# A change to a kernel

A Trainium2 kernel in Tile. Each change is traced through the code before it is run; then its result is given, and at the end why.

## The inputs

From the reference program:

~~~python
kernel_name = 'mk_adaln_d2_jaxref_r4_a226e6'
~~~

The reference program's inputs, by name, type and shape:

~~~text
L0_attn_x: float32 [8, 1024, 256]
L0_attn_W_query: float32 [256, 256]
L0_attn_W_key: float32 [256, 256]
L0_attn_W_value: float32 [256, 256]
L0_attn_W_proj: float32 [256, 256]
L0_attn_b_proj: float32 [256]
L0_ffn_W_r: float32 [256, 256]
L0_ffn_W_k: float32 [256, 256]
L0_ffn_W_v: float32 [256, 256]
L0_ffn_mu_r: float32 [256]
L0_ffn_mu_k: float32 [256]
L0_c: float32 [8, 256]
L0_wmod: float32 [256, 1536]
L1_attn_Wq: float32 [256, 256]
L1_attn_Wk: float32 [256, 256]
L1_attn_Wv: float32 [256, 256]
L1_attn_Wo: float32 [256, 256]
L1_ffn_W: float32 [256, 256]
L1_ffn_b: float32 [256]
L1_ffn_lora_down: float32 [4, 100]
L1_ffn_lora_up: float32 [50, 4]
L1_ffn_down_aux: float32 [100, 256]
L1_ffn_up_aux: float32 [256, 50]
L1_c: float32 [8, 256]
L1_wmod: float32 [256, 1536]
~~~

## The kernel

This version passes the check below. Lines that stand in the diff are not repeated here, as marked.

~~~python
# ... lines 1 to 4 stand in the diff
from concourse import mybir
from concourse._compat import with_exitstack
from concourse.masks import make_identity
F32 = mybir.dt.float32
F32R = mybir.dt.float32r
BF16 = mybir.dt.bfloat16
AF = mybir.ActivationFunctionType
ALU = mybir.AluOpType
B, T, D, H, DH = 8, 1024, 256, 16, 16
P = 128
# ... lines 15 to 30 stand in the diff
POSTB = (4.1, 5.3), (5.3, 6.6)
POSTL = 2.65, 3.9
@with_exitstack
def kernel_body(
    ctx: ExitStack,
    tc: tile.TileContext,
    x_in,
    wq0, wk0, wv0, wp0, bp0,
    wr0, wkf0, wvf0, mur0, muk0,
    ct0, wmod0,
    wq1, wk1, wv1, wo1,
    wf1, bf1, ldT, luT, daux, uauxT,
    ct1, wmod1,
    rows, rope,
    out,
# ... lines 46 to 52 stand in the diff
    ps = ctx.enter_context(tc.tile_pool(name="ps", bufs=1, space=bass.MemoryType.PSUM))
    dp = ctx.enter_context(tc.tile_pool(name="dp", bufs=1, space=bass.MemoryType.DRAM))
    def pa(name):
        return ps.tile([P, 512], F32, tag="pa", name=name, bufs=PAB)
    def small(name):
        return sp.tile([P, D], F32, tag="small", name=name, bufs=2)
    ident = cp.tile([P, P], F32, tag="ident", name="ident")
    make_identity(nc, ident)
    mask = cp.tile([P, 512], BF16, tag="mask", name="mask")
    POOL.memset(mask, 0.0)
    POOL.affine_select(mask[:, 512 - P :], mask[:, 512 - P :], [[-1, P]], ALU.is_ge, NBIG,
                       base=0, channel_multiplier=1)
    pw = cp.tile([P, 4], F32, tag="pw", name="pw")
    POOL.memset(pw, -0.5)
    NROW = 64
    scr = {(l, i, n): dp.tile([4, 2, NROW, 2, T], F32R, tag=f"scr{n}{l}{i}", name=f"scr{n}{l}{i}")
           for l in range(2) for i in range(2) for n in "qk"}
    def init_rows(l, i, c):
        tok = slice(c * 512, (c + 1) * 512)
        for n in "qk":
            POOL.dma_start(scr[l, i, n][:, :, 0:16, :, tok], rows[l, "qk".index(n), ..., tok])
    qt = [cp.tile([P, 2, 2, 512], F32R, tag=f"qt{i}", name=f"qt{i}") for i in range(NQ)]
    kh = [cp.tile([P, 2, 512], F32R, tag=f"kh{i}", name=f"kh{i}") for i in range(NK)]
    vt = [cp.tile([P, NB, 288], F32, tag=f"vt{i}", name=f"vt{i}") for i in range(2)]
    def init_q(i, eng):
        for e in range(2):
            eng.memset(qt[i][64 * (1 - e) : 64 * (2 - e), e].bitcast(F32), 0.0)
    def init_v(i):
        POOL.memset(vt[i][:, :, H * VW :], 0.0)
        POOL.memset(vt[i][:, :, 0 : H * VW].rearrange("p j (h w) -> p j h w", w=VW)[:, :, :, 16:17], 1.0)
    x1 = [dp.tile([T, D], F32, tag=f"x1_{b}", name=f"x1_{b}") for b in range(B)]
    modT, gates, silu = {}, {}, {}
    def mod_start(l, ct):
        c = cp.tile([P, 2, B], F32, tag=f"mod_c{l}", name=f"mod_c{l}")
        SP.dma_start(c, ct.rearrange("(k p) b -> p k b", p=P))
        e = cp.tile([P, 2, B], F32, tag=f"mod_e{l}", name=f"mod_e{l}")
        ACT.activation(e, c, AF.Exp, scale=-1.0)
        DVE.tensor_scalar(e, e, 1.0, None, ALU.add)
        DVE.reciprocal(e, e)
        DVE.tensor_tensor(c, c, e, ALU.mult)
# ... lines 93 to 102 stand in the diff
            for f in range(2):
                for k in range(2):
                    PE.matmul(p[:, f * B : (f + 1) * B], w[:, k, f * P : (f + 1) * P], s[:, k, :],
                              start=(k == 0), stop=(k == 1))
            DVE.tensor_scalar(m[:, fslot[ch], :, :], p[:, 0 : 2 * B].rearrange("p (f b) -> p f b", f=2),
                              1.0 if ch in (1, 4) else 0.0, None, ALU.add)
        else:
            for k in range(2):
                PE.matmul(p[:B, :D], s[:, k, :], w[:, k, :], start=(k == 0), stop=(k == 1))
            g = small(f"gate{l}_{ch}")[:B]
            DVE.tensor_copy(g, p[:B, :D])
            a = small(f"gabs{l}_{ch}")[:B]
            DVE.scalar_tensor_tensor(a, g, -1.0, g, ALU.mult, ALU.max)
            DVE.tensor_scalar(a, a, 0.25, None, ALU.max)
            DVE.tensor_scalar(g, g, 0.0, 2.0, ALU.is_ge, ALU.mult)
            DVE.scalar_tensor_tensor(g, g, 1.0, a, ALU.subtract, ALU.mult)
            SP.dma_start(gates[l][:, 0 if ch == 2 else 1, :], g)
    mu = cp.tile([P, 2, 2], F32, tag="mu", name="mu")
    SP.dma_start(mu[:, 0, :], mur0.rearrange("(k p) -> p k", p=P))
    SP.dma_start(mu[:, 1, :], muk0.rearrange("(k p) -> p k", p=P))
    def split(dst, src):
        DVE.tensor_copy(dst[:, 0], src)
        POOL.tensor_tensor(dst[:, 1], src, dst[:, 0].bitcast(F32), ALU.subtract)
    def weight(w, tag, name):
        raw = sp.tile([P, 2, D], F32, tag="wst", name=f"raw_{name}")
        SP.dma_start(raw, w.rearrange("(k p) n -> p k n", p=P))
        hl = wp.tile([P, 2, 2, D], F32R, tag=tag, name=f"w_{name}", bufs=1)
        split(hl, raw)
        return hl
    def gated(raw_src, g_bc, tag, name, scale=None):
        raw = sp.tile([P, 2, D], F32, tag="wst", name=f"rawg_{name}")
        SP.dma_start(raw, raw_src.rearrange("(k p) n -> p k n", p=P))
        wg = sp.tile([P, 2, D], F32, tag="wst", name=f"wg_{name}")
        gb = g_bc.unsqueeze(1).broadcast_to((P, 2, D))
        if scale is None:
            POOL.tensor_tensor(wg, raw, gb, ALU.mult)
        else:
            DVE.scalar_tensor_tensor(wg, raw, scale, gb, ALU.mult, ALU.mult)
        hl = wp.tile([P, 2, 2, D], F32R, tag=tag, name=f"wgs_{name}", bufs=1)
        split(hl, wg)
        return hl
    W = {}
    TERMS = ((0, 0), (0, 1), (1, 0))
    def layer_weights(l):
        if l == 0:
            W["q"], W["k"], W["v"] = (weight(w, t, f"{t}0") for w, t in ((wq0, "wq"), (wk0, "wk"), (wv0, "wv")))
        else:
            W["q"], W["k"], W["v"] = (weight(w, t, f"{t}1") for w, t in ((wq1, "wq"), (wk1, "wk"), (wv1, "wv")))
    def ffn_weights():
        W["r"], W["kf"] = weight(wr0, "wr", "r0"), weight(wkf0, "wkf", "kf0")
    wtot = dp.tile([D, D], F32, tag="wtot", name="wtot")
    def lora_weight():
        ld = small("ld")
# ... lines 156 to 167 stand in the diff
        DVE.tensor_copy(t2[:50, :], p2[:50, :D])
        ua = small("ua")
# ... lines 170 to 175 stand in the diff
        DVE.tensor_tensor(wt, wt, p3.rearrange("p (k n) -> p k n", k=2), ALU.add)
        SP.dma_start(wtot.rearrange("(k p) n -> p k n", p=P), wt)
    bias_bc = {}
    def bias_load(l, src):
        t = cp.tile([P, D], F32, tag=f"bias{l}", name=f"bias{l}")
        SP.dma_start(t, src.partition_broadcast(P))
        bias_bc[l] = t
    def layernorm_T(l, which, b, xt, name, ys):
        st = sp.tile([P, 4, 6], F32, tag="st", name=f"st_{name}")
        mv = sp.tile([P, 4, 2], F32, tag="mv", name=f"mv_{name}")
        for j in range(4):
            DVE.bn_stats(st[:, j, :], xt[:, j, :])
            DVE.bn_aggr(mv[:, j, :], st[:, j, :])
        rs = sp.tile([P, 4], F32, tag="rs", name=f"rs_{name}")
        DVE.tensor_scalar(rs, mv[:, :, 1], 1e-5, None, ALU.add)
        POOL.tensor_tensor(rs, rs, pw, ALU.pow)
        nb = sp.tile([P, 4], F32, tag="nb", name=f"nb_{name}")
        DVE.scalar_tensor_tensor(nb, mv[:, :, 0], -1.0, rs, ALU.mult, ALU.mult)
# ... lines 194 to 204 stand in the diff
    def split_T(ys, name):
        hl = []
        for k in range(2):
            h = sp.tile([P, 512], F32R, tag="h2", name=f"h_{name}_{k}", bufs=HB)
            DVE.tensor_copy(h, ys[k])
            lo = sp.tile([P, 512], F32R, tag="l2", name=f"l_{name}_{k}", bufs=HB)
            POOL.tensor_tensor(lo, ys[k], h.bitcast(F32), ALU.subtract)
            hl.append((h, lo))
        return hl
    def ytile(name):
        return sp.tile([P, 512], F32, tag="y2", name=name, bufs=YB)
    def proj_T(p, w, hl, m):
        n = 0
        for k in range(2):
# ... lines 219 to 230 stand in the diff
        xt = sp.tile([P, 4, D], F32, tag="x", name=name, bufs=XB)
        SP.dma_start(xt, src_x(l, b)[c * 512 : (c + 1) * 512, :].rearrange("(j p) d -> p j d", p=P))
        return xt
    def pre(u, c):
        l, b = divmod(u, B)
        if b == 0 and c == 0 and u != first:
            layer_weights(l)
        V = vt[u % 2]
        if True:
            tok = slice(c * 512, (c + 1) * 512)
            xt = load_x(l, b, c, f"xa_{u}_{c}")
# ... lines 242 to 255 stand in the diff
                        raw = ytile(f"raw{n}_{u}_{c}_{m}")
                        ACT.copy(raw, p)
                        DVE.tensor_copy(h, raw)
                        POOL.tensor_tensor(lo, raw, h.bitcast(F32), ALU.subtract)
                    else:
                        sw = ytile(f"sw{n}_{u}_{c}_{m}")
                        DVE.stream_shuffle(sw, p, SWAP)
                        t1 = ytile(f"rt{n}_{u}_{c}_{m}")
                        DVE.tensor_tensor(t1, p, cs[:, 0, :], ALU.mult)
                        POOL.tensor_tensor(sw, sw, cs[:, 1, :], ALU.mult)
                        POOL.tensor_tensor(t1, t1, sw, ALU.add)
                        ACT.copy(h, t1)
                        POOL.tensor_tensor(lo, t1, h.bitcast(F32), ALU.subtract)
                    dst = scr[l, u % 2, n].rearrange("g e r m t -> (g e) r m t")
# ... lines 270 to 279 stand in the diff
                    p.rearrange("p (j h w) -> p j h w", j=2, w=DH),
                )
    QK, NINIT = {}, [0]
    def load_qk(u, c, g, qi, kis):
        Q, K = qt[qi], [kh[i] for i, _ in kis]
        QK[u, c, g] = Q, K
        if NINIT[0] == qi:
            init_q(qi, POOL)
            NINIT[0] += 1
        sq, sk = scr[u // B, u % 2, "q"], scr[u // B, u % 2, "k"]
        for e in range(2):
            SP.dma_start(Q[64 * e : 64 * e + 64, e].bitcast(F32), sq[g, e, :, :, c * 512 : (c + 1) * 512].bitcast(F32))
        for i in range(c + 1):
            if kis[i][1]:
                SP.dma_start(K[i].bitcast(F32),
                             sk[g].rearrange("e r p t -> (e r) p t")[:, :, i * 512 : (i + 1) * 512].bitcast(F32))
        yield 1
    def rowmax(u, c, g):
        Q, K = QK[u, c, g]
        yield 1
        mx = sp.tile([P, 2, 2, 4], F32, tag="mx", name=f"mx_{u}_{g}_{c}")
        if c == 1:
            ml = sp.tile([P, 2, 2, 4], F32, tag="mlo", name=f"mlo_{u}_{g}")
        for p in range(2):
            for i in range(4):
                for hf in range(c + 1):
                    w = 512 if hf < c else P * (i + 1)
# ... lines 307 to 322 stand in the diff
        DVE.tensor_copy(mt, pt[:16, :P])
        for e in range(2):
# ... lines 325 to 331 stand in the diff
        Q, K = QK[u, c, g]
# ... lines 333 to 339 stand in the diff
                PE.matmul(pv[32 * i4 : 32 * i4 + 32, off:512], V[:, j, VW * h : VW * h + 32],
                          pt[:, i4, 0 : 512 - off], start=(j == 0), stop=(j == 4 * c + 3))
            if j == 4 * c + 3:
# ... lines 343 to 376 stand in the diff
        rdr = dp.tile([16, 512], F32, tag="rdr", name=f"rdr_{u}_{c}", bufs=3)
        rec = sp.tile([64, P], F32, tag="rec", name=f"rec_{u}_{c}")
        SP.dma_start(rec, CTX[u][c].rearrange("g (i r) (a f) -> (g i) r a f", r=32, f=P)[:, 16])
        DVE.reciprocal(rec, rec)
        SP.dma_start(rdr.rearrange("h (a f) -> (h a) f", f=P), rec)
        if c == 0:
            g_bc = sp.tile([P, 2, D], F32, tag="gbc", name=f"gbc_{u}", bufs=1)
            SP.dma_start(g_bc, gates[l][b].partition_broadcast(P))
            if l == 0:
                wo = gated(wp0, g_bc[:, 0], "wo", f"p_{u}")
                wf = gated(wvf0, g_bc[:, 1], "wf", f"v_{u}", scale=0.5)
            else:
                wo = gated(wo1, g_bc[:, 0], "wo", f"o_{u}")
                wf = gated(wtot, g_bc[:, 1], "wf", f"f_{u}")
            bb = sp.tile([P, D], F32, tag="bb", name=f"bb_{u}")
            POOL.tensor_tensor(bb, bias_bc[l], g_bc[:, l], ALU.mult)
            WG[u] = wo, wf, bb
        wo, wf, bb = WG[u]
        if True:
            ctx_n = []
            for p in range(2):
                cx = ytile(f"cx_{u}_{c}_{p}")
                SP.dma_start(cx, CTX[u][c].rearrange("g (e p r) t -> p (g e) r t", p=2, r=32)[p, :, 0:DH])
                rb = ytile(f"rb_{u}_{c}_{p}")
                SP.dma_start(rb, rdr.rearrange("(g e p) t -> p (g e) t", g=4, e=2)[p]
                             .rearrange("h (o t) -> h o t", o=1).broadcast_to((8, DH, 512)))
# ... lines 403 to 416 stand in the diff
            yield from layernorm_T(l, 1, b, xt, f"f_{u}_{c}", ys)
            if l == 0:
                new = sp.tile([P, 2, 1], F32, tag="carry", name=f"carry_{u}_{c}")
                for k in range(2):
                    ACT.copy(new[:, k, :], ys[k][:, 511:512])
                ds_ = []
                for k in range(2):
                    d = ytile(f"d_{u}_{c}_{k}")
                    DVE.tensor_tensor(d[:, 1:512], ys[k][:, 1:512], ys[k][:, 0:511], ALU.subtract)
                    if c == 0:
                        DVE.tensor_copy(d[:, 0:1], ys[k][:, 0:1])
                    else:
                        DVE.tensor_tensor(d[:, 0:1], ys[k][:, 0:1], CARRY[u][:, k, :], ALU.subtract)
# ... lines 430 to 436 stand in the diff
                        lo = sp.tile([P, 512], F32R, tag="l2", name=f"ml_{u}_{c}_{s_}_{k}", bufs=HB)
                        t = ds_[k] if s_ == 1 else ytile(f"mx_{u}_{c}_{k}")
                        DVE.scalar_tensor_tensor(t, ds_[k], mum1[:, s_, k : k + 1], ys[k], ALU.mult, ALU.add)
# ... lines 440 to 469 stand in the diff
                    POOL.tensor_tensor(xs, xs, ss, ALU.add)
                SP.dma_start(x1[b][c * 512 : (c + 1) * 512, :].rearrange("(j p) d -> p j d", p=P), xt)
# ... lines 472 to 482 stand in the diff
    SWAP = [(i // 16) * 16 + (i % 16 + 8) % 16 for i in range(32)]
    seq = list(range(2 * B)) if units is None else units
    first = seq[0]
    mum1 = cp.tile([P, 2, 2], F32, tag="mum1", name="mum1")
    def run(gen):
        n = 0
        for _ in gen:
            n += 1
        return n
    def chain(*gens):
        for g_ in gens:
            if g_ is not None:
# ... lines 495 to 547 stand in the diff
            tasks += [(u, c, g) for c in range(2) for g in range(4)]
        else:
            tasks += [(u, c, g) for g in range(4) for c in range(2)]
# ... lines 551 to 557 stand in the diff
        kis = []
        for half in range(c + 1):
            if half == 0 and c == 1 and tasks[n - 1] == (u, 0, g):
                kis.append((last, False))
            else:
                kis.append((nk % NK, True))
                nk += 1
        last = kis[0][0]
# ... lines 566 to 586 stand in the diff
            t0, t1 = POST[c]
# ... lines 588 to 610 stand in the diff
    sl = (2.0 ** (-8.0 * np.arange(1, H + 1, dtype=np.float32) / np.float32(H))).astype(np.float32)
    m, ex = np.frexp(sl.astype(np.float64))
    hi = np.ldexp(np.round(m * 4096.0) / 4096.0, ex)
    lo = sl.astype(np.float64) - hi
    pos = np.arange(T, dtype=np.float64)
    a = np.zeros((2, 2, 4, 2, 16, 2, T), np.float64)
    a[:, 1, :, :, 0] = 1.0
    for g in range(4):
        for e in range(2):
            for p in range(2):
                h = 8 * p + 2 * g + e
                for r, s in ((1, hi[h]), (3, lo[h])):
                    a[0, 0, g, e, r, p] = s
                    a[0, 0, g, e, r + 1, p] = -pos
                    a[0, 1, g, e, r, p] = pos
                    a[0, 1, g, e, r + 1, p] = s
    return a.astype(np.float32)
def _rope():
    inv = (np.float32(1.0) / np.float32(10000.0) ** (np.arange(0, DH, 2, dtype=np.float32) / np.float32(DH))).astype(np.float32)
    fr = np.outer(np.arange(T, dtype=np.float32), inv).astype(np.float32)
    emb = np.concatenate([fr, fr], axis=-1)
    cos, sin = np.cos(emb).T, np.sin(emb).T
    sin = sin * np.where(np.arange(DH) < DH // 2, -1.0, 1.0)[:, None]
    return np.ascontiguousarray(np.stack([np.tile(cos, (8, 1)), np.tile(sin, (8, 1))]).astype(np.float32))
def _consts():
    return ("rows", _rows()), ("rope", _rope())
_INS = [
    ("x_in", "L0_attn_x", False),
    ("wq0", "L0_attn_W_query", False), ("wk0", "L0_attn_W_key", False), ("wv0", "L0_attn_W_value", False),
    ("wp0", "L0_attn_W_proj", False), ("bp0", "L0_attn_b_proj", False),
    ("wr0", "L0_ffn_W_r", True), ("wkf0", "L0_ffn_W_k", True), ("wvf0", "L0_ffn_W_v", True),
    ("mur0", "L0_ffn_mu_r", False), ("muk0", "L0_ffn_mu_k", False),
    ("ct0", "L0_c", True), ("wmod0", "L0_wmod", False),
    ("wq1", "L1_attn_Wq", True), ("wk1", "L1_attn_Wk", True), ("wv1", "L1_attn_Wv", True), ("wo1", "L1_attn_Wo", True),
    ("wf1", "L1_ffn_W", True), ("bf1", "L1_ffn_b", False),
    ("ldT", "L1_ffn_lora_down", True), ("luT", "L1_ffn_lora_up", True),
    ("daux", "L1_ffn_down_aux", False), ("uauxT", "L1_ffn_up_aux", True),
    ("ct1", "L1_c", True), ("wmod1", "L1_wmod", False),
]
def kernel(**inputs):
    import concourse.bacc as bacc
    from concourse.bass_utils import run_bass_kernel_spmd
    nc = bacc.Bacc("TRN2", target_bir_lowering=False, num_devices=1)
    arrays, args = {}, []
    for arg, name, flip in _INS:
        a = np.asarray(inputs[name])
        a = np.ascontiguousarray(a.T if flip else a)
        arrays[f"in_{arg}_dram"] = a
        args.append(nc.dram_tensor(f"in_{arg}_dram", a.shape, mybir.dt.from_np(a.dtype), kind="ExternalInput").ap())
    for arg, a in _consts():
        arrays[f"in_{arg}_dram"] = a
        args.append(nc.dram_tensor(f"in_{arg}_dram", a.shape, F32, kind="ExternalInput").ap())
    args.append(nc.dram_tensor("out_0_dram", (B, T, D), F32, kind="ExternalOutput").ap())
    with tile.TileContext(nc, schedule_with_timeline_sim=True) as tc:
        kernel_body(tc, *args)
    r = run_bass_kernel_spmd(nc, [arrays], core_ids=[0])
    return r.results[0]["out_0_dram"]
~~~

## The check

Each version is built for the chip and then run in the instruction-level simulator with its race detector on. The run must end, and the outputs must be finite and agree with the reference within bounds. A version can fail by a data race, a semaphore race, a deadlock, NaN or inf, wrong values, a read of memory that it has not written, or a refusal by the build. The simulator fills memory that was never written with NaN and refuses most reads of bytes that still belong to an earlier tile. Tile gives a tile its slot at its first write; tiles of one tag take their slots in the order in which the code first writes them, while other ready work may be reordered; a deadlock over slots is found when the kernel is built. The race detector takes semaphore waits and drains, with what follows from them, as order. Queue order serves between TensorE's matmuls and transposes, except in the row-tile case below; on another engine it does not order a compute instruction's write after an earlier compute instruction's read, whatever the distance. It also counts as data races, when nothing orders them, two engines on one PSUM bank and 32-partition quadrant, reads included; two matmuls from different row tiles of one tiling mode into one bank and quadrant; and two Pool instructions in which different Q7 cores both read or both write the same 16 partitions, the cores being counted from each operand's start partition. A wait on an engine's compute instruction covers its earlier compute instructions. Most reads of SBUF or PSUM bytes last written under another tensor's name are refused, padding included.

## Change 1, to the kernel above

~~~diff
--- before.py
+++ after.py
@@ -1,4 +1,6 @@
+import heapq
 from contextlib import ExitStack
+from functools import partial
 import numpy as np
 import concourse.bass as bass
 import concourse.tile as tile
@@ -15,16 +17,11 @@
 NB = T // P
 NBIG = -3.0e38
 VW = 17
-GW = 4752.0
-HB, YB, PTB, LAG, PAB, SMB, STB = 4, 6, 3, 1, 2, 3, 2
+HB, YB, PTB, LAG, PAB, SMB, STB, XB = 4, 6, 3, 1, 2, 3, 2, 3
 NQ, NK = 4, 6
-AD = 1
-W0 = 1.5
-XB = 3
-NPRE, NPOST = 7.5, (9.5, 5.5)
-DBG = True
-JT = 0
-LEAD, PF, PINM, PINS = 1.0, 0.2, False, True
+CHAIN, DBG, JT = True, True, 0
+W0, WA, WB, WK, WP, WS, WF = 1.5, 1.2, 1.2, 0.8, 1.0, 1.0, 1.0
+LEAD, PF, MD = 1.0, 0.2, 2000
 PRE = (-0.5, 1.1), (1.1, 2.7)
 PRE_FIRST = 0.5
 POST = (4.1, 6.1), (6.1, 8.1)
@@ -46,7 +43,23 @@
     units=None,
 ):
     nc = tc.nc
-    PE, ACT, DVE, POOL, SP = nc.tensor, nc.scalar, nc.vector, nc.gpsimd, nc.sync
+    ACT, DVE, POOL, SP = nc.scalar, nc.vector, nc.gpsimd, nc.sync
+    class Ordered:
+        last = None
+        def chain(self, ins):
+            if CHAIN and self.last is not None:
+                tc.add_manual_dep(
+                    ins.ins, self.last.ins.name,
+                    mybir.DependencyInfo(mybir.DependencyClass.NoSync, mybir.DependencyReason.DATA),
+                    reason="order",
+                )
+            self.last = ins
+            return ins
+        def matmul(self, *args, **kw):
+            return self.chain(nc.tensor.matmul(*args, **kw))
+        def transpose(self, *args, **kw):
+            return self.chain(nc.tensor.transpose(*args, **kw))
+    PE = Ordered()
     cp = ctx.enter_context(tc.tile_pool(name="cp", bufs=1))
     wp = ctx.enter_context(tc.tile_pool(name="wp", bufs=2))
     sp = ctx.enter_context(tc.tile_pool(name="sp", bufs=2))
@@ -93,10 +106,12 @@
         silu[l] = c
         modT[l] = cp.tile([P, 4, 2, B], F32, tag=f"modT{l}", name=f"modT{l}")
         gates[l] = dp.tile([B, 2, D], F32, tag=f"gates{l}", name=f"gates{l}")
-    def mod_part(l, wmod, ch):
-        s, m = silu[l], modT[l]
+    def mod_load(l, wmod, ch):
         w = sp.tile([P, 2, D], F32, tag="wst", name=f"wmod{l}_{ch}")
         SP.dma_start(w, wmod.rearrange("(k p) n -> p k n", p=P)[:, :, ch * D : (ch + 1) * D])
+        return w
+    def mod_part(l, w, ch):
+        s, m = silu[l], modT[l]
         p = pa(f"pmod{l}_{ch}")
         fslot = {0: 0, 1: 1, 3: 2, 4: 3}
         if ch in fslot:
@@ -156,12 +171,14 @@
         SP.dma_start(ld[:100, 0:4], ldT)
         da = small("da")
         SP.dma_start(da[:100, :], daux)
+        yield 1
         p1 = pa("p_l1")
         PE.matmul(p1[:4, :D], ld[:100, 0:4], da[:100, :], start=True, stop=True)
         t1 = small("t1")
         DVE.tensor_copy(t1[:4, :], p1[:4, :D])
         lu = small("lu")
         SP.dma_start(lu[:4, 0:50], luT)
+        yield 1
         p2 = pa("p_l2")
         PE.matmul(p2[:50, :D], lu[:4, 0:50], t1[:4, :], start=True, stop=True)
         t2 = small("t2")
@@ -170,6 +187,7 @@
         SP.dma_start(ua[:50, :], uauxT)
         wt = sp.tile([P, 2, D], F32, tag="wst", name="wt")
         SP.dma_start(wt, wf1.rearrange("(k p) n -> p k n", p=P))
+        yield 1
         p3 = pa("p_l3")
         for k in range(2):
             PE.matmul(p3[:, k * D : (k + 1) * D], t2[:50, k * P : (k + 1) * P], ua[:50, :], start=True, stop=True)
@@ -194,11 +212,12 @@
         xn = xt if which == 0 else sp.tile([P, 4, D], F32, tag="xn", name=f"xn_{name}", bufs=1)
         for j in range(4):
             ACT.activation(xn[:, j, :], xt[:, j, :], AF.Identity, scale=rs[:, j : j + 1], bias=nb[:, j : j + 1])
-        yield 1
+        yield WA if which else WP
         for k in range(2):
             pt = pa(f"ptr_{name}_{k}")
             for j in range(4):
                 PE.transpose(pt[:, j * P : (j + 1) * P], xn[:, j, k * P : (k + 1) * P], ident)
+            yield 0.35
             ACT.activation(ys[k], pt, AF.Identity,
                            scale=modT[l][:, 2 * which + 1, k, b : b + 1],
                            bias=modT[l][:, 2 * which, k, b : b + 1])
@@ -219,12 +238,15 @@
             for wi, xi in TERMS:
                 PE.matmul(p, w[:, wi, k, m * P : (m + 1) * P], hl[k][xi], start=(n == 0), stop=(n == 5))
                 n += 1
+                yield 1 / 6
     def proj_tok(p, w, hl, j):
         n = 0
         for k in range(2):
             for wi, xi in TERMS:
                 PE.matmul(p, hl[k][xi][:, j * P : (j + 1) * P], w[:, wi, k, :], start=(n == 0), stop=(n == 5))
                 n += 1
+                if n % 2 == 0:
+                    yield 1 / 6
     def src_x(l, b):
         return x_in[b] if l == 0 else x1[b]
     def load_x(l, b, c, name):
@@ -242,14 +264,14 @@
             ys = [ytile(f"ya_{u}_{c}_{k}") for k in range(2)]
             yield from layernorm_T(l, 0, b, xt, f"a_{u}_{c}", ys)
             hl = split_T(ys, f"a_{u}_{c}")
+            yield WS
             if l == 1:
                 cs = sp.tile([P, 2, 512], F32, tag="cs", name=f"cs_{u}_{c}", bufs=1)
                 SP.dma_start(cs, rope[:, :, tok].rearrange("s p t -> p s t"))
             for m in range(2):
                 for n in ("q", "k"):
-                    yield 1
                     p = pa(f"p{n}_{u}_{c}_{m}")
-                    proj_T(p, W[n], hl, m)
+                    yield from proj_T(p, W[n], hl, m)
                     h = sp.tile([P, 512], F32R, tag="h2", name=f"{n}h_{u}_{c}_{m}", bufs=HB)
                     lo = sp.tile([P, 512], F32R, tag="l2", name=f"{n}l_{u}_{c}_{m}", bufs=HB)
                     if l == 0:
@@ -270,10 +292,9 @@
                     for t, part in enumerate((h, lo, h) if n == "q" else (h, h, lo)):
                         SP.dma_start(dst[:, 16 + 16 * t : 32 + 16 * t, m, tok].bitcast(F32), part.bitcast(F32))
             for jj in range(2):
-                yield 1
                 p = pa(f"pv_{u}_{c}_{jj}")
                 for j2 in range(2):
-                    proj_tok(p[:, j2 * D : (j2 + 1) * D], W["v"], hl, 2 * jj + j2)
+                    yield from proj_tok(p[:, j2 * D : (j2 + 1) * D], W["v"], hl, 2 * jj + j2)
                 j0 = 4 * c + 2 * jj
                 ACT.copy(
                     V[:, j0 : j0 + 2, 0 : H * VW].rearrange("p j (h w) -> p j h w", w=VW)[:, :, :, 0:DH],
@@ -307,16 +328,16 @@
                     sm = [ps.tile([P, 512], F32, tag="sm", name=f"sm_{u}_{g}_{p}_{c}_{i}_{hf}_{e}", bufs=SMB) for e in range(2)]
                     for e in range(2):
                         PE.matmul(sm[e][:, :w], Q[:, e, p, i * P : (i + 1) * P], K[hf][:, p, 0:w], start=True, stop=True)
-                    for e in range(2):
                         if hf < c:
                             DVE.tensor_reduce(ml[:, e, p, i : i + 1], sm[e][:, :w], mybir.AxisListType.X, ALU.max)
                         else:
                             dump = sp.tile([P, 512], BF16, tag="dump", name=f"dump_{u}_{g}_{p}_{c}_{i}_{e}")
                             DVE.tensor_tensor_reduce(dump[:, :w], sm[e][:, :w], mask[:, 512 - w :], -1.0, 3.0e38,
                                                      ALU.add, ALU.min, mx[:, e, p, i : i + 1])
-                yield 4 * c + i + 1
+                        yield w + 64
         if c == 1:
             DVE.scalar_tensor_tensor(mx, ml, -1.0, mx, ALU.mult, ALU.min)
+        yield MD
         pt = pa(f"pmx_{u}_{g}_{c}")
         PE.transpose(pt[:16, :P], mx.rearrange("q e p i -> q (e p i)"), ident)
         mt = sp.tile([16, P], F32R, tag="mt", name=f"mt_{u}_{g}_{c}")
@@ -325,7 +346,7 @@
             SP.dma_start(Q[64 * e : 64 * e + 1, e].bitcast(F32), mt[8 * e : 8 * e + 8].bitcast(F32))
         MDONE.add((u, c, g))
         yield 1
-    CTX, ANCHOR = {}, []
+    CTX, PEND = {}, []
     MDONE = set()
     def attend(u, c, g):
         assert (u, c, g) in MDONE, (u, c, g)
@@ -333,7 +354,6 @@
         V = vt[u % 2]
         if g == 0 and c == 0:
             CTX[u] = dp.tile([2, 4, P, 512], F32, tag="ctx", name=f"ctx_{u}", bufs=2)
-        pend = []
         def flush(pv, c, j, off, pt):
             for i4 in (3, 2, 1, 0):
                 h = 8 * (i4 % 2) + 2 * g + i4 // 2
@@ -343,34 +363,30 @@
                 cu = sp.tile([P, 512], F32, tag="cu", name=f"cu_{u}_{g}_{c}", bufs=2)
                 ACT.copy(cu, pv)
                 SP.dma_start(CTX[u][c, g], cu)
-        if True:
-            pv = ps.tile([P, 512], F32, tag="pv", name=f"pvo_{u}_{g}_{c}", bufs=1)
-            for j in range(4 * c + 4):
-                off = max(0, P * j - 512 * c)
-                w = 512 - off
-                pt = sp.tile([P, 4, 512], F32, tag="pt", name=f"pt_{u}_{g}_{c}_{j}", bufs=PTB)
-                n = 2 if w <= 256 else 1
-                for p0 in range(0, 2, n):
-                    st = [ps.tile([P, 512], F32, tag="st" if STB else "pa", name=f"st_{u}_{g}_{c}_{j}_{p0}_{e}", bufs=STB or PAB) for e in range(2)]
-                    for p in range(p0, p0 + n):
-                        for e in range(2):
-                            mm_ = PE.matmul(
-                                st[e][:, (p - p0) * w : (p - p0 + 1) * w],
-                                K[j // 4][64 * e : 64 * e + 64, p, (j % 4) * P : (j % 4 + 1) * P],
-                                Q[64 * e : 64 * e + 64, e, p, off:512], start=True, stop=True)
-                            ANCHOR.append(mm_)
+            return 4 * (512 - off) + 150
+        pv = ps.tile([P, 512], F32, tag="pv", name=f"pvo_{u}_{g}_{c}", bufs=1)
+        for j in range(4 * c + 4):
+            off = max(0, P * j - 512 * c)
+            w = 512 - off
+            pt = sp.tile([P, 4, 512], F32, tag="pt", name=f"pt_{u}_{g}_{c}_{j}", bufs=PTB)
+            n = 2 if w <= 256 else 1
+            for p0 in range(0, 2, n):
+                st = [ps.tile([P, 512], F32, tag="st", name=f"st_{u}_{g}_{c}_{j}_{p0}_{e}", bufs=STB) for e in range(2)]
+                for p in range(p0, p0 + n):
                     for e in range(2):
-                        ACT.activation(pt[:, 2 * e + p0 : 2 * e + p0 + n, :w],
-                                       st[e][:, : n * w].rearrange("k (p q) -> k p q", p=n), AF.Exp, scale=0.25)
-                if P * j >= 512 * c:
-                    POOL.affine_select(pt[:, :, 0:P], pt[:, :, 0:P], [[0, 4], [1, P]], ALU.is_ge, 0.0,
-                                       base=0, channel_multiplier=-1)
-                pend.append((pv, c, j, off, pt))
-                if len(pend) > LAG:
-                    flush(*pend.pop(0))
-                yield max(w, 200) / GW
-        for args in pend:
-            flush(*args)
+                        PE.matmul(st[e][:, (p - p0) * w : (p - p0 + 1) * w],
+                                  K[j // 4][64 * e : 64 * e + 64, p, (j % 4) * P : (j % 4 + 1) * P],
+                                  Q[64 * e : 64 * e + 64, e, p, off:512], start=True, stop=True)
+                for e in range(2):
+                    ACT.activation(pt[:, 2 * e + p0 : 2 * e + p0 + n, :w],
+                                   st[e][:, : n * w].rearrange("k (p q) -> k p q", p=n), AF.Exp, scale=0.25)
+                yield 2 * n * max(w, 256)
+                if p0 == 0 and len(PEND) >= LAG:
+                    yield PEND.pop(0)()
+            if P * j >= 512 * c:
+                POOL.affine_select(pt[:, :, 0:P], pt[:, :, 0:P], [[0, 4], [1, P]], ALU.is_ge, 0.0,
+                                   base=0, channel_multiplier=-1)
+            PEND.append(partial(flush, pv, c, j, off, pt))
     CARRY, WG = {}, {}
     def post(u, c):
         l, b = divmod(u, B)
@@ -403,14 +419,13 @@
                 POOL.tensor_tensor(rb, cx, rb, ALU.mult)
                 ctx_n.append(rb)
             hl = split_T(ctx_n, f"c_{u}_{c}")
-            yield W0 - 1
+            yield W0
             xt = load_x(l, b, c, f"xb_{u}_{c}")
             POOL.tensor_tensor(xt, xt, bb.unsqueeze(1).broadcast_to((P, 4, D)), ALU.add) if l == 0 else None
             for jj in range(2):
-                yield 1
                 p = pa(f"po_{u}_{c}_{jj}")
                 for j2 in range(2):
-                    proj_tok(p[:, j2 * D : (j2 + 1) * D], wo, hl, 2 * jj + j2)
+                    yield from proj_tok(p[:, j2 * D : (j2 + 1) * D], wo, hl, 2 * jj + j2)
                 xs = xt[:, 2 * jj : 2 * jj + 2, :].rearrange("p j d -> p (j d)")
                 DVE.tensor_tensor(xs, xs, p, ALU.add)
             ys = [ytile(f"yf_{u}_{c}_{k}") for k in range(2)]
@@ -430,7 +445,7 @@
                     ds_.append(d)
                 CARRY[u] = new
                 mixed = []
-                for s_ in range(2):
+                def mix(s_):
                     mixed.append([])
                     for k in range(2):
                         h = sp.tile([P, 512], F32R, tag="h2", name=f"mh_{u}_{c}_{s_}_{k}", bufs=HB)
@@ -440,30 +455,31 @@
                         DVE.tensor_copy(h, t)
                         POOL.tensor_tensor(lo, t, h.bitcast(F32), ALU.subtract)
                         mixed[s_].append((h, lo))
-                    if s_ == 0:
-                        sig = sp.tile([P, 4, D], F32, tag="sc", name=f"sig_{u}_{c}", bufs=1)
-                        for jj in range(2):
-                            yield 1
-                            p = pa(f"pr_{u}_{c}_{jj}")
-                            for j2 in range(2):
-                                proj_tok(p[:, j2 * D : (j2 + 1) * D], W["r"], mixed[0], 2 * jj + j2)
-                            ACT.activation(sig[:, 2 * jj : 2 * jj + 2, :], p.rearrange("p (j d) -> p j d", j=2),
-                                           AF.Tanh, scale=0.5)
+                mix(0)
+                yield WB
+                sig = sp.tile([P, 4, D], F32, tag="sc", name=f"sig_{u}_{c}", bufs=1)
+                for jj in range(2):
+                    p = pa(f"pr_{u}_{c}_{jj}")
+                    for j2 in range(2):
+                        yield from proj_tok(p[:, j2 * D : (j2 + 1) * D], W["r"], mixed[0], 2 * jj + j2)
+                    ACT.activation(sig[:, 2 * jj : 2 * jj + 2, :], p.rearrange("p (j d) -> p j d", j=2),
+                                   AF.Tanh, scale=0.5)
+                    if jj == 0:
+                        mix(1)
                 kas = []
                 for m in range(2):
-                    yield 1
                     p = pa(f"pk_{u}_{c}_{m}")
-                    proj_T(p, W["kf"], mixed[1], m)
+                    yield from proj_T(p, W["kf"], mixed[1], m)
                     kr_ = ytile(f"kr_{u}_{c}_{m}")
                     ACT.activation(kr_, p, AF.Relu)
                     POOL.tensor_tensor(kr_, kr_, kr_, ALU.mult)
                     kas.append(kr_)
                 hl = split_T(kas, f"k_{u}_{c}")
+                yield WK
                 for jj in range(2):
-                    yield 1
                     p = pa(f"pf_{u}_{c}_{jj}")
                     for j2 in range(2):
-                        proj_tok(p[:, j2 * D : (j2 + 1) * D], wf, hl, 2 * jj + j2)
+                        yield from proj_tok(p[:, j2 * D : (j2 + 1) * D], wf, hl, 2 * jj + j2)
                     xs = xt[:, 2 * jj : 2 * jj + 2, :].rearrange("p j d -> p (j d)")
                     ss = sig[:, 2 * jj : 2 * jj + 2, :].rearrange("p j d -> p (j d)")
                     DVE.scalar_tensor_tensor(ss, ss, 1.0, p, ALU.add, ALU.mult)
@@ -472,11 +488,11 @@
             else:
                 hl = split_T(ys, f"f_{u}_{c}")
                 POOL.tensor_tensor(xt, xt, bb.unsqueeze(1).broadcast_to((P, 4, D)), ALU.add)
+                yield WF
                 for jj in range(2):
-                    yield 1
                     p = pa(f"pf_{u}_{c}_{jj}")
                     for j2 in range(2):
-                        proj_tok(p[:, j2 * D : (j2 + 1) * D], wf, hl, 2 * jj + j2)
+                        yield from proj_tok(p[:, j2 * D : (j2 + 1) * D], wf, hl, 2 * jj + j2)
                     xs = xt[:, 2 * jj : 2 * jj + 2, :].rearrange("p j d -> p (j d)")
                     DVE.tensor_tensor(xs, xs, p, ALU.add)
                 SP.dma_start(out[b, c * 512 : (c + 1) * 512, :].rearrange("(j p) d -> p j d", p=P), xt)
@@ -495,53 +511,54 @@
                 yield from g_
     def setup():
         init_v(1)
-        for ch in (2, 3, 4, 5):
-            mod_part(0, wmod0, ch)
-            yield
-        DVE.tensor_scalar(mum1, mu, -1.0, None, ALU.add)
-        bias_load(0, bp0)
-        bias_load(1, bf1)
+        mods = [(0, wmod0, ch) for ch in (2, 3, 4, 5)] + [(1, wmod1, ch) for ch in range(6)]
+        w = mod_load(*mods[0])
+        yield 1
+        for n, (l, src, ch) in enumerate(mods):
+            nxt = mod_load(*mods[n + 1]) if n + 1 < len(mods) else None
+            if n == 3:
+                mod_start(1, ct1)
+            mod_part(l, w, ch)
+            w = nxt
+            if n == 3:
+                DVE.tensor_scalar(mum1, mu, -1.0, None, ALU.add)
+                bias_load(0, bp0)
+                bias_load(1, bf1)
+            yield 1
         ffn_weights()
-        yield
+        yield 1
         for c in range(2):
             init_rows(0, 1, c)
             for i in range(2):
                 init_rows(1, i, c)
-        mod_start(1, ct1)
-        for ch in range(6):
-            mod_part(1, wmod1, ch)
-            yield
-        lora_weight()
-        yield
+        yield 1
+        yield from lora_weight()
     init_rows(0, 0, 0)
     mod_start(0, ct0)
+    mods = [mod_load(0, wmod0, ch) for ch in (1, 0)]
     for ch in (1, 0):
-        mod_part(0, wmod0, ch)
+        mod_part(0, mods[1 - ch], ch)
     init_v(0)
     layer_weights(0)
     run(pre(first, 0))
+    init_rows(0, 0, 1)
     NPIECE = {}
     class Stream:
-        def __init__(self, gen, t0, t1, n, key=None, pin=False):
-            self.pin, self.key = pin, key
-            self.gen, self.t0, self.t1, self.n, self.done, self.live = gen, t0, t1, n, 0, True
-        def advance(self, t):
-            if self.pin and len(ANCHOR) >= AD:
-                with tc.issue_after(ANCHOR[-AD].ins):
-                    self.emit(t)
-            else:
-                self.emit(t)
-        def emit(self, t):
-            want = (t - self.t0) * self.n / (self.t1 - self.t0) if t < self.t1 else 10**9
-            while self.live and self.done < want:
-                step = next(self.gen, 0)
-                if step == 0:
-                    self.live = False
-                    if self.key:
-                        NPIECE[self.key] = self.done
-                else:
-                    self.done += step or 1
-    dur = 1352 / GW, 3400 / GW
+        def __init__(self, gen, t0, t1, total, key=None):
+            self.gen, self.t, self.rate, self.key, self.done = gen, t0, (t1 - t0) / total, key, 0
+        def step(self):
+            cost = next(self.gen, None)
+            if cost is None:
+                if self.key:
+                    NPIECE[self.key] = self.done
+                return False
+            self.done += cost
+            self.t += cost * self.rate
+            return True
+    ecost = 11352, 28336
+    mcost = 6144 + MD, 15360 + MD
+    gw = sum(ecost)
+    dur = ecost[0] / gw, ecost[1] / gw
     tasks = []
     for u in seq:
         if u in (seq[0], seq[-1]):
@@ -551,7 +568,7 @@
     start = [0.0]
     for u, c, g in tasks:
         start.append(start[-1] + dur[c])
-    streams = [Stream(setup(), 0, 1.5, 12)]
+    streams = [Stream(setup(), 0, 1.5, 16, "setup")]
     mend = 0.0
     qfree, kfree, nk = [0.0] * NQ, [0.0] * NK, 0
     for n, (u, c, g) in enumerate(tasks):
@@ -566,21 +583,22 @@
         t0 = max([start[n] - LEAD - PF, qfree[n % NQ]] + [kfree[i] for i, new in kis if new])
         if u == first and c == 1:
             t0 = max(t0, PRE_FIRST)
-        qfree[n % NQ] = start[n + 1]
+        qfree[n % NQ] = start[n + 1] + 0.02
         for i, _ in kis:
-            kfree[i] = start[n + 1]
+            kfree[i] = start[n + 1] + 0.02
         load, m = load_qk(u, c, g, n % NQ, kis), rowmax(u, c, g)
         if n == 0:
             run(load)
             run(m)
             continue
         t1 = max(start[n] - LEAD, t0, mend)
-        mend = t2 = max(start[n] - LEAD + dur[c], min(t1 + dur[c] * 0.4, start[n] - 0.03))
-        if DBG and (t1 > start[n] - LEAD or t2 > start[n] - 0.03):
+        mend = t2 = max(start[n] - LEAD + dur[c], min(t1 + dur[c] * 0.4, start[n] - 0.08))
+        if DBG and (t1 > start[n] - LEAD or t2 > start[n] - 0.08):
             print("LATE", (u, c, g), t0 - start[n], t1 - start[n], t2 - start[n])
-        streams.append(Stream(load, t0, t0, 2))
-        streams.append(Stream(m, t1, t2, 54 if c else 22, f"m{c}", PINM))
-    init_rows(0, 0, 1)
+        t2 += (t2 - t1) * MD / (mcost[c] - MD)
+        streams.append(Stream(load, t0, t0 + 0.01, 1))
+        streams.append(Stream(m, t1, t2, mcost[c], f"m{c}"))
+    NPRE, NPOST = 6.7 + WP + WS, (8.7 + W0 + WA + WB + WK, 4.7 + W0 + WA + WF)
     for s, u in enumerate(seq):
         l = u // B
         for c in range(2):
@@ -588,23 +606,24 @@
             if s == len(seq) - 2:
                 t0, t1 = POSTB[c]
             if s == len(seq) - 1:
-                t0, t1 = POSTL if c == 0 else (10, 10)
-            streams.append(Stream(post(u, c), 4 * s + t0 + JT, 4 * s + t1 + JT, NPOST[l], f"post{l}", PINS))
+                t0, t1 = POSTL if c == 0 else (100, 101)
+            streams.append(Stream(post(u, c), 4 * s + t0 + JT, 4 * s + t1 + JT, NPOST[l], f"post{l}"))
             if s + 1 < len(seq):
                 t0, t1 = PRE[c]
-                streams.append(Stream(pre(seq[s + 1], c), 4 * s + t0, 4 * s + t1, NPRE, f"pre{l}", PINS))
-    streams.append(Stream(pre(first, 1), 0, PRE_FIRST, NPRE, "pre0", PINS))
-    streams.sort(key=lambda x: x.t0)
-    t = 0.0
-    for n, task in enumerate(tasks):
-        t = start[n]
-        for step in attend(*task):
-            t += step
-            for st in streams:
-                if st.live and st.t0 < t - 1e-6:
-                    st.advance(t + 1e-6)
-    for st in streams:
-        run(st.gen)
+                streams.append(Stream(pre(seq[s + 1], c), 4 * s + t0, 4 * s + t1, NPRE, f"pre{l}"))
+    streams.append(Stream(pre(first, 1), 0, PRE_FIRST, NPRE, "pre0"))
+    def attention():
+        for task in tasks:
+            yield from attend(*task)
+        while PEND:
+            PEND.pop(0)()
+    streams.append(Stream(attention(), 0, len(seq) * 4, gw * 4 * len(seq), "E"))
+    heap = [(st.t, n, st) for n, st in enumerate(streams)]
+    heapq.heapify(heap)
+    while heap:
+        _, n, st = heapq.heappop(heap)
+        if st.step():
+            heapq.heappush(heap, (st.t, n, st))
     if DBG:
         print(NPIECE)
 def _rows():
~~~

### Trace

1. The hunks in order.
 - Constants: `PAB` stays 2, `SMB` 3, `STB` 2, `XB` 3; adds `CHAIN = True`, the weights `WA`, `WB`, `WK`, `WP`, `WS`, `WF` and `MD`.
 - `PE` becomes `Ordered`: each matmul or transpose gets a NoSync edge to the previous one.
 - `mod_part` is split into `mod_load` (tag `wst`) and the compute (tag `pa`); `lora_weight` becomes a generator.
 - `layernorm_T`: new weights, and a yield between the transposes into `pt` (tag `pa`) and the ACT read.
 - `proj_T` and `proj_tok` yield inside the accumulation into a `pa` tile; callers use `yield from`.
 - `rowmax`: reduces directly after each matmul, yields per `e`, then `yield MD` before `pmx`.
 - `attend`: the pending flush is global in `PEND`; yields are costs.
 - `post`: `mix(1)` moves between the two `pr` tiles.
 - `setup`: prefetches the modulation weights.
 - The streams run from a heap keyed by time, one yield at a time.

2. PSUM banks: `pa` 2, `sm` 3, `st` 2, `pv` 1 give 8 banks of 2 KiB, which is exactly the 8 the Trainium skill (PSUM page) gives per partition. Space closes.

3. `attend`/`PEND`. Is `pv` (bufs=1) first written while the old one is open? Trip j=0 of the next task emits its score matmuls, yields, then `PEND.pop(0)()` flushes the old last j and reads the old `pv` with `ACT.copy(cu, pv)`. The new `pv` is first written only when its own j=0 is flushed, during j=1. The final `while PEND` drains the rest. `PTB=3` holds at most the pending and the current `pt`. Closed.

4. `rowmax` costs: for c=0, sum of `w + 64` over i is 1280 + 256 = 1536, times 2 (p) times 2 (e) = 6144, matching `mcost`. For c=1, 2·2·(1536 + 4·576) = 15360, also matching. The assertion on `MDONE`: in the tight case t2 is at start − 0.08, and the extension for c=1 with t2−t1 at most 0.4·0.714 is 0.286·2000/15360 = 0.037. `pmx` is then emitted by about start − 0.04, before `attend` of the task. Closed.

5. `sm`: both tiles of a pair are created together but take a slot at first write, and each is read by DVE in the same step. One trip never holds a half-written `sm` over a yield. Closed.

6. `Ordered`. `tc.add_manual_dep(ins.ins, self.last.ins.name, ...)` with `self.last = ins` makes every PE instruction follow the previous PE instruction in code order. `CHAIN` is True, so the scheduler may not move a later matmul ahead of one that cannot get its slot. Other engines keep their freedom. For each tag, the question becomes: can a PE instruction need a slot whose release depends on a later PE instruction?

7. `pa`, single stream. `proj_T` emits matmul n=0, then `yield 1 / 6`, and so on to n=5. The tile holds its slot from n=0 until the evacuation, and that needs matmul n=5. Formerly all six matmuls were emitted between two yields, so no other stream's `pa` came in between. Now each open projection keeps one of two slots over five or more switches. Two streams in this state fill `pa`. Can a third PE first write to `pa` be emitted then?

8. Streams around t=0 with `seq` = 0..15.
 - A: `pre(seq[1], 0)`, `PRE[0] = (-0.5, 1.1)`, `NPRE = 6.7 + 1 + 1 = 8.7`. The yields sum to 1 + 2·0.35 + 1 + 6 = 8.7, so the count agrees. Rate 1.6/8.7 = 0.1839.
 - B: `pre(first, 1)` from 0 to `PRE_FIRST` 0.5, rate 0.5/8.7 = 0.05747.
 - S: `setup()` from 0 to 1.5 with total 16, rate 0.09375.

9. A by hand: at −0.5, load and statistics; −0.316, transposes k=0; −0.252, k=1; −0.187, `split_T`, then `yield WS`; −0.003, first matmul of `pq` m=0. The next five come every 0.0307: 0.027, 0.058, 0.089, 0.119, 0.150. At 0.181 the tile is evacuated, and in the same step `pk` m=0 is opened with its first matmul. Its second is at 0.212, its sixth near 0.334.

10. B by hand: at 0, load; 0.0575 and 0.0776, transposes; 0.0977, `split_T`; 0.1552, first matmul of its `pq` m=0. Then every 0.0096: 0.1648, 0.1743, 0.1839, 0.1935, 0.2031; evacuation at 0.2126.

11. S by hand: step at 0 does `init_v(1)` and `mod_load`. Step at 0.09375 emits `mod_part` n=0. Step at 0.1875 emits n=1, ch 3, whose first matmul writes `p = pa("pmod0_3")`.

12. At 0.09375 is there already a conflict? A's `pq` is open with two matmuls to come; B's `ptr` k=1 has all four transposes emitted and waits only for an ACT read whose emission comes at 0.0977. ACT is not in the chain, so it can be scheduled as ready work and free the slot. This place does not by itself deadlock.

13. At 0.1875: A's `pk` m=0 has one matmul emitted and five to come. B's `pq` m=0 has four emitted (0.1552 to 0.1839) and two to come. Both `pa` slots are held by half-accumulated tiles. `pmod0_3` needs a third. Margins: A's state lasts from 0.181 to 0.365, B's from 0.155 to 0.213, so 0.1875 is inside both by 0.006 or more; float rounding cannot move it.

14. The cycle: the `pmod0_3` matmul waits for a `pa` release; B's release needs its matmul at 0.1935 and later; that matmul has a chain edge back to the `pmod0_3` matmuls. A's remaining matmuls are behind them too. No reordering of ACT, DVE or DMA frees a slot. The cycle does not depend on timing, because the emission order is fixed by Python and the chain pins PE to it.

15. Could this be local to setup? In the steady state `post` of u−1 occupies 4s+0.1 to 4s+4.1 and `pre` of u+1 4s−0.5 to 4s+2.7, both with long open projections, while each `rowmax` ends in `PE.transpose(pt[:16, :P], ...)` into a new `pa`. The same three-way demand can recur there with `pmx`.

16. `h2` (HB=4): `mix(1)` after `pr` jj=0 makes four mixed tiles beside `pre`'s two `hl` tiles. `pr` jj=1 reads only `mixed[0]`, so `mix(1)` can wait for it. Whether every interleaving escapes the chain was not followed further; the `pa` cycle does not need it.

17. Weighing. Values, hazards and space show no definite fault. The `pa` cycle of steps 13 and 14 is certain on every schedule, and is found when Tile assigns slots during the build, before anything is simulated. The forecast is a deadlock over the two `pa` slots at `pmod0_3`.

Verdict before the run: it deadlocks (chance of passing: 6 in 100).

### Result

The version deadlocked.

~~~text
DeadlockException: Deadlock detected!
Tile cs_8_1_17599 (needed by I-17600, InstDMACopy from kernel.py::270) is waiting for a slot of tag 'cs' of pool 'sp' (bufs=1); all of that tag's slots are held by cs_8_0_16591.
Tile xa_2_1_3410 (needed by I-3411, InstDMACopy from kernel.py::254) is waiting for a slot of tag 'x' of pool 'sp' (bufs=3); all of that tag's slots are held by xa_1_1_1432, xa_2_0_2506, xb_0_0_2948.
Tile wmod0_5_798 (needed by I-799, InstDMACopy from kernel.py::111) is waiting for a slot of tag 'wst' of pool 'sp' (bufs=2); all of that tag's slots are held by wmod0_3_561, wmod0_4_679.
Tile qh_1_0_0_664 (needed by I-668, InstTensorCopy from kernel.py::280) is waiting for a slot of tag 'h2' of pool 'sp' (bufs=4); all of that tag's slots are held by h_a_0_1_0_575, h_a_0_1_1_579, h_a_1_0_0_406, h_a_1_0_1_410.
Tile pmod0_3_681 (needed by I-682, InstMatmult from kernel.py::59) is waiting for a slot of tag 'pa' of pool 'ps' (bufs=2); all of that tag's slots are held by pk_1_0_0_673, pq_0_1_0_640.
If the tiles on a line above must be live at the same time, raise bufs= for their tag or give some of them another tag.
  line 683, in kernel: with tile.TileContext(nc, schedule_with_timeline_sim=True) as tc:
~~~

## Trying a fix

Steps 13 and 14 found it: `pmod0_3_681` (I-682) waits for `pa`, held by the unfinished `pk_1_0_0_673` and `pq_0_1_0_640`. A third `pa` bank is needed; `sm` can give it, since `rowmax` now reduces each tile directly after its matmul. The fine yields and `CHAIN` stay.

~~~diff
--- before.py
+++ after.py
@@ -18,5 +18,5 @@
 NBIG = -3.0e38
 VW = 17
-HB, YB, PTB, LAG, PAB, SMB, STB, XB = 4, 6, 3, 1, 2, 3, 2, 3
+HB, YB, PTB, LAG, PAB, SMB, STB, XB = 4, 6, 3, 1, 3, 2, 2, 3
 NQ, NK = 4, 6
 CHAIN, DBG, JT = True, True, 0
~~~

At most two streams hold `pa` over a yield: two `pre`, or one `pre` and one `post`. `mod_part` and `pmx` open and evacuate within one step, so three slots suffice. PSUM stays at 3 + 2 + 2 + 1 = 8 banks. The risk is `h2` at 4 and `y2` at 6: near the start both `pre` streams fill `h2`, and their raw tiles reach exactly 6 before the first one ends. By that count it closes, narrowly. Chance of passing: 76 in 100.

The patched version passed the check.

The run confirms that this version builds and passes with three `pa` and two `sm` banks; it was not run on a chip. The patch cures the fault for the check and keeps the fine yields and the chain. It gives up one `sm` tile of lookahead. "A third `pa` bank is needed" is too strong: fewer open projections would also do. The narrow `h2` and `y2` count was not tested alone, and no line of the kernel enforces it.

## Why change 1 failed

The rule is that a tile's slot returns only after its last use, so a PE chain in emission order must not put that use behind a first write that needs the slot. It comes from the code: the `pa` count and `Ordered.chain`. The message shows the full slots, not the chain. Before the change, each projection was emitted whole between yields, with no PE chain.

On a chip. The build stops while the instructions are being ordered, so no program exists and nothing reaches a chip.

The trace in hindsight. Steps 7 to 14 decided it, and those steps hold. The result also bears out step 12: `pmod0_2` is first written before `pmod0_3` and is not among the waiting tiles.

Step 16 left out the two early `pre` streams: their `h_a_0_1` and `h_a_1_0` pairs fill all four `h2` slots, and `qh_1_0_0_664` waits there. The patched version keeps `HB` at 4 and the same time windows and passes, so that wait alone does not block once `pa` has three slots. Step 15's overlap of `post`, `pre` and `pmx` also remains, and three slots carry it. How the two-slot version would have fared there was not run.

To carry over. When a change lets a generator yield inside an accumulation and also chains the PE instructions in emission order, count the half-open tiles of each tag across all streams alive at the same time, setup included, and add the tile that the next step opens, against that tag's `bufs`.
